# A change to a kernel

A Trainium2 kernel in raw Bass. Each change is traced through the code before it is run; then its result is given, and at the end why.

## The inputs

From the reference program:

~~~python
kernel_name = 'mk_vit_tower_postln_d1_tok_img256_r4_776b69'
~~~

The reference program's inputs, by name, type and shape:

~~~text
x: float32 [16, 3, 96, 96]
L0_tok_W: float32 [64, 768]
L0_tok_b: float32 [64]
L0_attn_Wq: float32 [64, 64]
L0_attn_Wk: float32 [64, 64]
L0_attn_Wv: float32 [64, 64]
L0_ffn_gate_w: float32 [64, 16]
L0_ffn_gate_b: float32 [16]
L0_ffn_w1: float32 [16, 64, 128]
L0_ffn_b1: float32 [16, 128]
L0_ffn_w2: float32 [16, 128, 64]
L0_ffn_b2: float32 [16, 64]
L0_ffn_gamma: float32 [64]
L0_ffn_beta: float32 [64]
~~~

## The kernel

This version passes the check below. Lines that stand in the diff are not repeated here, as marked.

~~~python
from contextlib import ExitStack
import concourse.bass as bass
from concourse import mybir
F32 = mybir.dt.float32
BF16 = mybir.dt.bfloat16
U32 = mybir.dt.uint32
ALU = mybir.AluOpType
ACT = mybir.ActivationFunctionType
AX_X = mybir.AxisListType.X
PATCH = 16
TOPK = 2
EPS = 1e-5
MASKED = -1.0e10
OTHER_IMAGE = -1.0e30
TABLES = "natural_log_exp_and_others"
WARM = 8
# ... lines 17 to 33 stand in the diff
        def sem(name):
            return ctx.enter_context(nc.semaphore(name))
        def bc(ap, shape):
            return ap.to_broadcast(shape)
        xk = sb("xk", [P, HALVES, CH, HT])
        tokwb_sb = sb("tokwb_sb", [P, CH * D + 1])
        tokw_sb = tokwb_sb[:, 0:CH * D].rearrange("p (c d) -> p c d", c=CH)
        tok_b = tokwb_sb[:, CH * D:CH * D + 1]
        small_sb = sb("small_sb", [D, small.shape[1]])
# ... lines 43 to 51 stand in the diff
        cenb = sb("cenb", [D + 1, D])
        mask = sb("mask", [TT, TT])
        iota_e = sb("iota_e", [TT, E])
        eps_t = sb("eps_t", [TT, 1])
        one_t = sb("one_t", [P, 1])
        zeros = sb("zeros", [P, 512], BF16)
        sel = sb("sel", [P, PAIRS // 2, 2, D])
        gcen = sb("gcen", [D, D])
        a2 = sb("a2", [P, 2, D])
        wv2 = sb("wv2", [P, D])
        betac = sb("betac", [TT, D])
        gate_c = sb("gate_c", [D, E])
        w1c = sb("w1c", [P, PAIRS, F])
        hT = sb("hT", [P, HALVES, HT])
        tT = sb("tT", [P, HALVES, HT])
        nsmax = sb("nsmax", [TT, HALVES, NT])
        e_sb = sb("e_sb", [TT, HALVES, NT, TT])
        ssum = sb("ssum", [TT, HALVES, NT])
        srec = sb("srec", [TT, HALVES, NT])
        vs = sb("vs", [TT, HALVES, NT, D])
        sq = sb("sq", [TT, HALVES, 3, NT, D])
        var = sb("var", [TT, HALVES, 3, NT])
        lnv = sb("lnv", [TT, HALVES, 3, NT])
        rstd = sb("rstd", [TT, HALVES, 3, NT])
        y1d = sb("y1d", [TT, HALVES, NT, 2, D])
        yb = sb("yb", [TT, HALVES, NT, D])
        y1T = sb("y1T", [P, HALVES, HT])
        top = sb("top", [TT, HALVES, NT, 8])
        topi = sb("topi", [TT, HALVES, NT, 8], U32)
        gd = sb("gd", [TT, HALVES, NT])
        gw = sb("gw", [TT, HALVES, NT, TOPK])
        gden = sb("gden", [TT, HALVES, NT])
        hot = sb("hot", [TT, HALVES, NT, TOPK, E])
        g = sb("g", [TT, HALVES, NT, 2, D])
        gT = sb("gT", [P, HALVES, HT])
        xg = sb("xg", [P, HALVES, PAIRS, HT])
        hid = sb("hid", [F, HALVES, E, HT])
        moe = sb("moe", [P, HALVES, HT])
        y3 = sb("y3", [TT, HALVES, NT, D])
        fin = sb("fin", [TT, HALVES, NT, D])
        banks = ctx.enter_context(nc.psum_tensor("banks", [P, 8, 512], F32))
        def tiles(bank, width):
            return banks[0:TT, bank, 0:NT * width].rearrange("p (t d) -> p t d", t=NT)
        p_a, p_wv, p_cgc, p_betac = banks[:, 5, 0:D], banks[:, 6, 0:D], banks[:, 7, 0:D], banks[0:TT, 7, D:2 * D]
        p_h = [banks[:, b, 0:HT] for b in (0, 4)]
        p_t = [banks[:, b, 0:HT] for b in (1, 5)]
# ... lines 98 to 104 stand in the diff
        p_gT = [banks[:, b, 0:HT] for b in (4, 7)]
# ... lines 106 to 112 stand in the diff
        zeros_ready, filled, consts, cenb_ready, g_zero, sel_ready = (
            sem(n) for n in ("zeros_ready", "filled", "consts", "cenb_ready", "g_zero", "sel_ready"))
        gcen_ready, a_psum, wv_psum, cgc_psum = (sem(n) for n in ("gcen_ready", "a_psum", "wv_psum", "cgc_psum"))
        a_ready, wv_ready, cgc_ready = sem("a_ready"), sem("wv_ready"), sem("cgc_ready")
        gate_psum, gate_ready, w1_psum, w1_ready = (
            sem(n) for n in ("gate_psum", "gate_ready", "w1_psum", "w1_ready"))
        h_psum, h_ready, t_psum, t_ready = sem("h_psum"), sem("h_ready"), sem("t_psum"), sem("t_ready")
        s_psum, smax_ready, e_ready, srec_ready = sem("s_psum"), sem("smax_ready"), sem("e_ready"), sem("srec_ready")
        v_psum, vs_ready, y_psum = sem("v_psum"), sem("vs_ready"), sem("y_psum")
        sq_ready = [sem(f"sq_ready{k}") for k in range(3)]
        var_ready = [sem(f"var_ready{k}") for k in range(3)]
        ln_ready = [sem(f"ln_ready{k}") for k in range(3)]
        rstd_ready = [sem(f"rstd_ready{k}") for k in range(3)]
        y1_ready, yb_ready, yT_psum, yT_ready = sem("y1_ready"), sem("yb_ready"), sem("yT_psum"), sem("yT_ready")
        lg_psum, top_ready, topi_ready = sem("lg_psum"), sem("top_ready"), sem("topi_ready")
        gd_ready, ge_ready, gden_ready, gw0_ready, gw_ready = (
            sem(n) for n in ("gd_ready", "ge_ready", "gden_ready", "gw0_ready", "gw_ready"))
        hot_ready, hotw_ready, g_ready, gT_psum, gT_ready = (
            sem(n) for n in ("hot_ready", "hotw_ready", "g_ready", "gT_psum", "gT_ready"))
        gb_psum, xg_ready, hid_psum, hid_ready = sem("gb_psum"), sem("xg_ready"), sem("hid_psum"), sem("hid_ready")
        moe_psum, moe_ready, cc_psum = sem("moe_psum"), sem("moe_ready"), sem("cc_psum")
        y3_ready, fin_ready, out_done = sem("y3_ready"), sem("fin_ready"), sem("out_done")
        out_v = out.rearrange("b n d -> (b n) d").rearrange("(h t p) d -> h p t d", h=HALVES, t=NT)
# ... lines 136 to 151 stand in the diff
            nc.gpsimd.memset(ident[:, :], 0.0).then_inc(filled, 1)
            nc.gpsimd.memset(mask[:, :], 0.0).then_inc(filled, 1)
            nc.gpsimd.memset(cenb[:, :], -1.0 / D).then_inc(filled, 1)
            nc.gpsimd.memset(eps_t[:, :], EPS).then_inc(consts, 1)
            nc.gpsimd.memset(one_t[:, :], 1.0).then_inc(consts, 1)
            nc.gpsimd.iota(iota_e[:, :], pattern=[[1, E]], base=0, channel_multiplier=0,
                           allow_small_or_imprecise_dtypes=True).then_inc(consts, 1)
            pool.wait_ge(filled, 4)
            nc.gpsimd.affine_select(out=cen2, in_=cen2, compare_op=ALU.not_equal, fill=1.0 - 1.0 / D,
                                    base=0, pattern=[[-1, D]], channel_multiplier=1).then_inc(filled, 1)
            nc.gpsimd.affine_select(out=mask[:, :], in_=mask[:, :], compare_op=ALU.is_gt, fill=MASKED * SCALE,
                                    base=0, pattern=[[-1, TT]], channel_multiplier=1).then_inc(filled, 1)
            nc.gpsimd.affine_select(out=ident[:, :], in_=ident[:, :], compare_op=ALU.not_equal, fill=1.0,
                                    base=0, pattern=[[-1, TT]], channel_multiplier=1).then_inc(consts, 1)
            pool.wait_ge(filled, 6)
            nc.gpsimd.affine_select(out=cen2, in_=cen2, compare_op=ALU.not_equal, fill=1.0 - 1.0 / D,
                                    base=-D, pattern=[[-1, D]], channel_multiplier=1).then_inc(consts, 1)
            nc.gpsimd.affine_select(out=mask[:, 0:N], in_=mask[:, 0:N], compare_op=ALU.is_ge, fill=OTHER_IMAGE,
                                    base=N - 1, pattern=[[0, N]], channel_multiplier=-1).then_inc(consts, 1)
            nc.gpsimd.affine_select(out=mask[:, N:TT], in_=mask[:, N:TT], compare_op=ALU.is_ge, fill=OTHER_IMAGE,
                                    base=-N, pattern=[[0, N]], channel_multiplier=1).then_inc(consts, 1)
            nc.gpsimd.affine_select(out=cenb[:, :], in_=cenb[:, :], compare_op=ALU.not_equal, fill=1.0 - 1.0 / D,
                                    base=0, pattern=[[-1, D]], channel_multiplier=1).then_inc(cenb_ready, 1)
            pool.wait_ge(cenb_ready, 1)
            nc.gpsimd.memset(cenb[D:D + 1, :], 1.0 / D).then_inc(cenb_ready, 1)
            pool.wait_ge(cenb_ready, 2)
            nc.gpsimd.memset(g[:, :, :, :, :], 0.0).then_inc(g_zero, 1)
            nc.gpsimd.memset(sel[:, :, :, :], 0.0).then_inc(sel_ready, 1)
            for r in range(2):
                pool.wait_ge(sel_ready, r + 1)
                nc.gpsimd.affine_select(out=sel[:, :, :, :], in_=sel[:, :, :, :], compare_op=ALU.not_equal, fill=1.0,
                                        base=-(D + 2) * r, pattern=[[-4, PAIRS // 2], [-1, 2], [0, D]],
                                        channel_multiplier=1).then_inc(sel_ready, 1)
        @block.scalar
        def _(act):
            def tokens(h):
                act.wait_ge(h_psum, h + 1)
                nc.scalar.activation(hT[:, h, :], p_h[h], ACT.Identity, bias=tok_b).then_inc(h_ready, 1)
            def exps(h):
                act.wait_ge(smax_ready, h + 1)
# ... lines 192 to 204 stand in the diff
            def w1_copy(k):
                act.wait_ge(w1_psum, k + 1)
                nc.scalar.copy(w1c[:, PG * k:PG * (k + 1), :].rearrange("p a f -> p (a f)"), p_w1[k]).then_inc(w1_ready, 1)
            def gate_exp(h):
                act.wait_ge(gd_ready, h + 1)
                nc.scalar.activation(gw[:, h, :, 1], gd[:, h, :], ACT.Exp).then_inc(ge_ready, 1)
            def gT_copy(h):
                act.wait_ge(gT_psum, h + 1)
                nc.scalar.copy(gT[:, h, :], p_gT[h]).then_inc(gT_ready, 1)
            def relu(h, p):
                act.wait_ge(hid_psum, h * PAIRS + p + 1)
# ... lines 216 to 233 stand in the diff
            nc.scalar.activation(a2[:, :, :], bc(p_a.unsqueeze(1), [P, 2, D]), ACT.Copy, scale=SCALE).then_inc(a_ready, 1)
            act.wait_ge(tokw_in, 16)
            tokens(0)
            exps(0)
# ... lines 238 to 281 stand in the diff
                dve.wait_ge(t_psum, h + 1)
                nc.vector.tensor_copy(tT[:, h, :], p_t[h]).then_inc(t_ready, 1)
# ... lines 284 to 299 stand in the diff
                nc.vector.tensor_tensor(y1d[:, h, :, :, :], bc(p_y[h].unsqueeze(2), shape),
                                        bc(rstd[:, h, 0, :].unsqueeze(2).unsqueeze(3), shape),
                                        ALU.mult).then_inc(y1_ready, 1)
            def y1_beta(h):
# ... lines 304 to 311 stand in the diff
                dve.wait_ge(top_ready, NT * (h + 1))
# ... lines 313 to 318 stand in the diff
                nc.vector.tensor_tensor(hot[:, h, :, :, :], bc(iota_e[:, :].unsqueeze(1).unsqueeze(1), shape),
                                        bc(topi[:, h, :, 0:TOPK].unsqueeze(3), shape),
                                        ALU.is_equal).then_inc(hot_ready, 1)
                dve.wait_ge(gden_ready, h + 1)
                nc.vector.reciprocal(gw[:, h, :, 0], gden[:, h, :]).then_inc(gw0_ready, 1)
                dve.wait_ge(gw0_ready, h + 1)
                nc.vector.tensor_tensor(gw[:, h, :, 1], gw[:, h, :, 1], gw[:, h, :, 0], ALU.mult).then_inc(gw_ready, 1)
                dve.wait_ge(gw_ready, h + 1)
                dve.wait_ge(hot_ready, h + 1)
                nc.vector.tensor_tensor(hot[:, h, :, :, :], hot[:, h, :, :, :],
                                        bc(gw[:, h, :, :].unsqueeze(3), shape), ALU.mult).then_inc(hotw_ready, 1)
                dve.wait_ge(hotw_ready, h + 1)
                dve.wait_ge(g_zero, 1)
                twice = [TT, NT, 2, E]
                nc.vector.tensor_tensor(g[:, h, :, :, 0:E], bc(hot[:, h, :, 0, :].unsqueeze(2), twice),
                                        bc(hot[:, h, :, 1, :].unsqueeze(2), twice), ALU.add).then_inc(g_ready, 1)
# ... lines 335 to 405 stand in the diff
                pe.wait_ge(x_in[h][j], 16)
                for c in range(*X_PARTS[j]):
                    half = slice(D * (c % 2), D * (c % 2 + 1))
                    mm = nc.tensor.matmul(p_h[h][half, :], tokw_sb[:, c, :], xk[:, h, c, :],
                                          start=(c < 2), stop=(c >= CH - 2))
                if j == len(X_PARTS) - 1:
                    mm.then_inc(h_psum, 1)
            def mask_scores(h):
                nc.tensor.matmul(p_s[h], ident[:, :], bc(mask[:, :].unsqueeze(1), [TT, NT, TT]),
                                 start=True, stop=False, skip_group_check=True)
            def project(h):
                pe.wait_ge(h_ready, h + 1)
                nc.tensor.matmul(p_t[h], a2[:, :, :].rearrange("p a d -> p (a d)"), hT[:, h, :],
                                 start=True, stop=True).then_inc(t_psum, 1)
            def scores(h):
                pe.wait_ge(t_ready, h + 1)
                for t in range(NT):
                    cols = slice(TT * t, TT * (t + 1))
                    mm = nc.tensor.matmul(p_s[h][:, t, :], hT[:, h, cols], tT[:, h, cols],
                                          start=False, stop=True, skip_group_check=True)
                mm.then_inc(s_psum, 1)
            def value_rows(h):
                for t in range(NT):
                    mm = nc.tensor.matmul(p_v[h][:, t, :], hT[:, h, TT * t:TT * (t + 1)], wv2[:, :],
                                          start=True, stop=True)
                mm.then_inc(v_psum, 1)
            def residual(h):
                for t in range(NT):
                    nc.tensor.matmul(p_y[h][:, t, :], hT[:, h, TT * t:TT * (t + 1)], cen2,
                                     start=(t == 0), stop=False, skip_group_check=True)
            def attend(h):
                pe.wait_ge(vs_ready, h + 1)
                for t in range(NT):
                    mm = nc.tensor.matmul(p_y[h][:, t, :], e_sb[:, h, t, :], vs[:, h, t, :],
                                          start=False, stop=True, skip_group_check=True)
                mm.then_inc(y_psum, 1)
            def y1_transpose(h):
                pe.wait_ge(y1_ready, h + 1)
                for t in range(NT):
                    mm = nc.tensor.transpose(p_yT[h][:, TT * t:TT * (t + 1)],
                                             y1d[:, h, t, :, :].rearrange("p a d -> p (a d)"), ident[:, :])
                mm.then_inc(yT_psum, 1)
            def w1_centre(k):
                for r in range(2):
                    mm = nc.tensor.matmul(p_w1[k][D * r:D * (r + 1), :], cenb[:, :],
                                          w1x_v[:, r, PG * k:PG * (k + 1), :].rearrange("k p f -> k (p f)"),
                                          start=True, stop=True)
                mm.then_inc(w1_psum, 1)
            def logits(h):
                pe.wait_ge(yT_ready, h + 1)
                for t in range(NT):
                    mm = nc.tensor.matmul(p_lg[h][:, t, :], y1T[0:D, h, TT * t:TT * (t + 1)], gate_c[:, :],
                                          start=True, stop=True)
                mm.then_inc(lg_psum, 1)
            def gates_transpose(h):
                pe.wait_ge(g_ready, h + 1)
                for t in range(NT):
                    mm = nc.tensor.transpose(p_gT[h][:, TT * t:TT * (t + 1)],
                                             g[:, h, t, :, :].rearrange("p r k -> p (r k)"), ident[:, :])
                mm.then_inc(gT_psum, 1)
            def gates_spread(h, j):
                i = h * PAIRS + 2 * j
                pe.wait_ge(gT_ready, h + 1)
                if i:
                    pe.wait_ge(xg_ready, i)
                for r in range(2):
                    rows = slice(D * r, D * (r + 1))
                    nc.tensor.matmul(p_gb[r], sel[rows, j, :, :].rearrange("k a d -> k (a d)"), gT[rows, h, :],
                                     start=True, stop=True).then_inc(gb_psum, 1)
            def gates_spread_first(p):
                pe.wait_ge(g_ready, 1)
                for t in range(NT):
                    for r in range(2):
                        e = 2 * p + r
                        mm = nc.tensor.matmul(p_gb[p][D * r:D * (r + 1), TT * t:TT * (t + 1)],
                                              bc(g[:, 0, t, 0, e:e + 1], [TT, D]), ident[:, :], start=True, stop=True)
                mm.then_inc(gb_psum, 1)
            def experts_in(h, p):
                i = h * PAIRS + p
                pe.wait_ge(xg_ready, i + 1)
                if i >= RING:
                    pe.wait_ge(hid_ready, i - RING + 1)
                for r in range(2):
                    rows = slice(D * r, D * (r + 1))
                    mm = nc.tensor.matmul(p_hid[:, 2 * (p % RING) + r, :], w1c[rows, p, :], xg[rows, h, p, :],
                                          start=True, stop=True)
                mm.then_inc(hid_psum, 1)
            def experts_out(h, p):
                pe.wait_ge(hid_ready, h * PAIRS + p + 1)
                for r in range(2):
                    e = 2 * p + r
                    mm = nc.tensor.matmul(p_moe[h][D * r:D * (r + 1), :], w2_sb[:, e, :], hid[:, h, e, :],
                                          start=(p == 0), stop=(p == PAIRS - 1))
                if p == PAIRS - 1:
# ... lines 500 to 510 stand in the diff
                for _ in range(n):
                    nc.tensor.matmul(banks[:, bank, :], zeros[:, 0:P], zeros[:, :], start=True, stop=True)
            pe.wait_ge(zeros_ready, 1)
            keep_warm(WARM, 4)
            pe.wait_ge(consts, 7)
            pe.wait_ge(small_in, 16)
            for r in range(2):
                mm = nc.tensor.matmul(p_a[D * r:D * (r + 1), :], wq, wk, start=True, stop=True)
            mm.then_inc(a_psum, 1)
            for r in range(2):
                mm = nc.tensor.matmul(p_wv[D * r:D * (r + 1), :], wv, cen2[0:D, :], start=True, stop=True)
# ... lines 522 to 531 stand in the diff
            pe.wait_ge(a_ready, 1)
            project(0)
            pe.wait_ge(wv_ready, 1)
            value_rows(0)
            scores(0)
            residual(0)
# ... lines 538 to 594 stand in the diff
            gates_spread(1, 1)
            experts_out(1, 0)
            experts_in(1, 2)
            experts_in(1, 3)
            gates_spread(1, 2)
            combine(0)
            experts_out(1, 1)
            experts_out(1, 2)
            experts_in(1, 4)
            experts_in(1, 5)
            gates_spread(1, 3)
            experts_bias(1)
            experts_out(1, 3)
            experts_out(1, 4)
            experts_in(1, 6)
            experts_in(1, 7)
            experts_out(1, 5)
# ... lines 612 to 617 stand in the diff
    from concourse.bass_utils import run_bass_kernel_spmd
    a = {k: np.asarray(v) for k, v in inputs.items()}
    x = a["x"]
    B, C, H, W = x.shape
    nh, nw = H // PATCH, W // PATCH
    D, K = a["L0_tok_W"].shape
    E, _, F = a["L0_ffn_w1"].shape
# ... lines 625 to 631 stand in the diff
    tok_b = np.pad(a["L0_tok_b"], (0, 128 - D))
# ... lines 633 to 643 stand in the diff
    args = [nc.dram_tensor(k, v.shape, mybir.dt.from_np(v.dtype), kind="ExternalInput").ap()
            for k, v in arrays.items()]
    out = nc.dram_tensor("out", (B, nh * nw, D), F32, kind="ExternalOutput").ap()
    vit_tower(nc, *args, out)
    r = run_bass_kernel_spmd(nc, [arrays], core_ids=[0])
    return r.results[0]["out"]
~~~

## The check

Each version is built for the chip and then run in the instruction-level simulator with its race detector on. The run must end, and the outputs must be finite and agree with the reference within bounds. A version can fail by a data race, a semaphore race, a deadlock, NaN or inf, wrong values, a read of memory that it has not written, or a refusal by the build. The simulator fills memory that was never written with NaN and refuses most reads of bytes that still belong to an earlier tile.

## Change 1, to the kernel above

~~~diff
--- before.py
+++ after.py
@@ -17,17 +17,17 @@
 def vit_tower(nc: bass.Bass, x_kt, tokw, small, w1x, w2, out):
     P, HALVES, CH, HT = x_kt.shape
     D = small.shape[0]
-    F, E = w2.shape[0], w2.shape[1] // D
+    F, E = w2.shape[0], w2.shape[1] // D - 1
     PAIRS = E // 2
     N = out.shape[1]
     TT = 2 * N
     NT = HT // TT
     SCALE = float(D) ** -0.5
     RING, GB = 2, 2
-    WG = 2
-    PG = PAIRS // WG
+    PG = 2
+    WG = PAIRS // PG
     assert P == 2 * D == F and NT * TT == HT and out.shape[0] * N == HALVES * HT and CH % 2 == 0
-    assert w1x.shape[0] == D + 1 and PG * F == 512
+    assert w1x.shape[0] == D + 1
     with ExitStack() as ctx:
         def sb(name, shape, dt=F32):
             return ctx.enter_context(nc.sbuf_tensor(name, shape, dt))
@@ -43,9 +43,9 @@
         w1x_sb = sb("w1x_sb", [D + 1, E * F + E])
         w1x_v = w1x_sb[:, 0:E * F].rearrange("k (r p f) -> k r p f", r=2, p=PAIRS)
         gatex = w1x_sb[:, E * F:E * F + E]
-        w2_sb = sb("w2_sb", [F, E, D])
-        wq, wk, wv, b2 = (small_sb[:, D * k:D * (k + 1)] for k in range(4))
-        gamma, beta = (small_sb[:, 4 * D + k:4 * D + k + 1] for k in range(2))
+        w2_sb = sb("w2_sb", [F, E + 1, D])
+        wq, wk, wv = (small_sb[:, D * k:D * (k + 1)] for k in range(3))
+        gamma, beta = (small_sb[:, 3 * D + k:3 * D + k + 1] for k in range(2))
         ident = sb("ident", [TT, TT])
         cc2 = sb("cc2", [P, 2, D])
         cen2, cgc2 = cc2[:, 0, :], cc2[:, 1, :]
@@ -98,7 +98,7 @@
         p_s = [tiles(b, TT) for b in (2, 6)]
         p_v = [tiles(b, D) for b in (3, 7)]
         p_gate = banks[0:D, 1, 0:E]
-        p_w1 = [banks[:, b, :] for b in (2, 3)]
+        p_w1 = [banks[:, b, 0:PG * F] for b in (3, 0, 1, 4)]
         p_y = [tiles(b, D) for b in (0, 7)]
         p_yT = [banks[:, b, 0:HT] for b in (1, 7)]
         p_lg = [tiles(b, E) for b in (2, 7)]
@@ -106,7 +106,8 @@
         p_gb = [banks[:, b, 0:HT] for b in (5, 6)]
         p_hid = banks[:, 0:4, 0:HT]
         p_moe = [banks[:, b, 0:HT] for b in (4, 7)]
-        p_cc = [tiles(b, 2 * D) for b in (4, 5)]
+        p_cc = [tiles(b, 2 * D) for b in (4, 5, 6)]
+        ENDS = ((0, 0, NT, p_cc[0]), (1, 0, NT // 2, p_cc[1]), (1, NT // 2, NT, p_cc[2]))
         X_PARTS = tuple((c, c + 2) for c in range(0, CH, 2))
         x_in = [[sem(f"x_in{h}{c}") for c in range(len(X_PARTS))] for h in range(HALVES)]
         tokw_in, small_in, w1_in, w2_in = (sem(n) for n in ("tokw_in", "small_in", "w1_in", "w2_in"))
@@ -136,16 +137,15 @@
         block = ctx.enter_context(nc.Block())
         @block.sync
         def _(sp):
-            sp.dma_start(tokwb_sb[:, :], tokw).then_inc(tokw_in, 16)
             for h in range(HALVES):
                 for j, (c0, c1) in enumerate(X_PARTS):
                     sp.dma_start(xk[:, h, c0:c1, :], x_kt[:, h, c0:c1, :]).then_inc(x_in[h][j], 16)
             sp.dma_start(w1x_sb[:, :], w1x).then_inc(w1_in, 16)
             sp.dma_start(w2_sb[:, :, :].rearrange("f e d -> f (e d)"), w2).then_inc(w2_in, 16)
-            for h in range(HALVES):
-                sp.wait_ge(fin_ready, h + 1)
-                sp.dma_start(out_v[h], fin[:, h, :, :]).then_inc(out_done, 16)
-            sp.wait_ge(out_done, 16 * HALVES)
+            for k, (h, t0, t1, _) in enumerate(ENDS):
+                sp.wait_ge(fin_ready, k + 1)
+                sp.dma_start(out_v[h][:, t0:t1, :], fin[:, h, t0:t1, :]).then_inc(out_done, 16)
+            sp.wait_ge(out_done, 16 * len(ENDS))
         @block.gpsimd
         def _(pool):
             nc.gpsimd.memset(cen2, -1.0 / D).then_inc(filled, 1)
@@ -192,13 +192,32 @@
                 for t in range(NT):
                     nc.scalar.activation(e_sb[:, h, t, :], p_s[h][:, t, :], ACT.Exp, bias=nsmax[:, h, t:t + 1],
                                          accum_out=ssum[:, h, t:t + 1]).then_inc(e_ready, 1)
-            def squares(h, k, src):
-                nc.scalar.activation(sq[:, h, k, :, :], src, ACT.Square, scale=D ** -0.5).then_inc(sq_ready[k], 1)
-            def inverse_deviation(h, k):
-                act.wait_ge(var_ready[k], h + 1)
-                nc.scalar.activation(lnv[:, h, k, :], var[:, h, k, :], ACT.Ln, bias=eps_t[:, :]).then_inc(ln_ready[k], 1)
-                act.wait_ge(ln_ready[k], h + 1)
-                nc.scalar.activation(rstd[:, h, k, :], lnv[:, h, k, :], ACT.Exp, scale=-0.5).then_inc(rstd_ready[k], 1)
+            def squares1(h):
+                act.wait_ge(y_psum, h + 1)
+                nc.scalar.activation(sq[:, h, 0, :, :], p_y[h], ACT.Square, scale=D ** -0.5).then_inc(sq_ready[0], 1)
+            def squares2(k):
+                h, t0, t1, cc = ENDS[k]
+                act.wait_ge(cc_psum, k + 1)
+                nc.scalar.activation(sq[:, h, 1, t0:t1, :], cc[:, t0:t1, 0:D], ACT.Square,
+                                     scale=D ** -0.5).then_inc(sq_ready[1], 1)
+            def squares3(k):
+                h, t0, t1, _ = ENDS[k]
+                act.wait_ge(y3_ready, k + 1)
+                nc.scalar.activation(sq[:, h, 2, t0:t1, :], y3[:, h, t0:t1, :], ACT.Square,
+                                     scale=D ** -0.5).then_inc(sq_ready[2], 1)
+            def inverse_deviation(i, k, h, t0, t1):
+                act.wait_ge(var_ready[i], k + 1)
+                nc.scalar.activation(lnv[:, h, i, t0:t1], var[:, h, i, t0:t1], ACT.Ln,
+                                     bias=eps_t[:, :]).then_inc(ln_ready[i], 1)
+                act.wait_ge(ln_ready[i], k + 1)
+                nc.scalar.activation(rstd[:, h, i, t0:t1], lnv[:, h, i, t0:t1], ACT.Exp,
+                                     scale=-0.5).then_inc(rstd_ready[i], 1)
+            def values(h):
+                act.wait_ge(srec_ready, h + 1)
+                act.wait_ge(v_psum, h + 1)
+                for t in range(NT):
+                    ins = nc.scalar.activation(vs[:, h, t, :], p_v[h][:, t, :], ACT.Copy, scale=srec[:, h, t:t + 1])
+                ins.then_inc(vs_ready, 1)
             def yT_copy(h):
                 act.wait_ge(yT_psum, h + 1)
                 nc.scalar.activation(y1T[:, h, :], p_yT[h], ACT.Identity, bias=one_t[:, :]).then_inc(yT_ready, 1)
@@ -216,18 +235,18 @@
                 slot = 2 * (p % RING)
                 nc.scalar.activation(hid[:, h, 2 * p:2 * p + 2, :], p_hid[:, slot:slot + 2, :],
                                      ACT.Relu).then_inc(hid_ready, 1)
-            def moe_copy(h):
+            def moe_copy(k):
+                h, t0, t1, _ = ENDS[k]
+                cols = slice(TT * t0, TT * t1)
                 act.wait_ge(moe_psum, h + 1)
-                nc.scalar.copy(moe[D:P, h, :], p_moe[h][D:P, :]).then_inc(moe_ready, 1)
-            def squares1(h):
-                act.wait_ge(y_psum, h + 1)
-                squares(h, 0, p_y[h])
-            def squares2(h):
-                act.wait_ge(cc_psum, h + 1)
-                squares(h, 1, p_cc[h][:, :, 0:D])
-            def squares3(h):
-                act.wait_ge(y3_ready, h + 1)
-                squares(h, 2, y3[:, h, :, :])
+                nc.scalar.copy(moe[D:P, h, cols], p_moe[h][D:P, cols]).then_inc(moe_ready, 1)
+            def inverse1(h):
+                inverse_deviation(0, h, h, 0, NT)
+            def inverse2(k):
+                inverse_deviation(1, k, *ENDS[k][0:3])
+            def inverse3(k):
+                inverse_deviation(2, k, *ENDS[k][0:3])
+            act.dma_start(tokwb_sb[:, :], tokw).then_inc(tokw_in, 16)
             act.dma_start(small_sb[:, :], small).then_inc(small_in, 16)
             nc.scalar.preload_act_table_set(TABLES)
             act.wait_ge(a_psum, 1)
@@ -238,44 +257,51 @@
             tokens(1)
             act.wait_ge(consts, 7)
             squares1(0)
-            inverse_deviation(0, 0)
+            inverse1(0)
+            exps(1)
             w1_copy(0)
-            yT_copy(0)
-            exps(1)
             gate_exp(0)
             w1_copy(1)
+            values(1)
+            w1_copy(2)
+            w1_copy(3)
+            squares1(1)
+            inverse1(1)
             gT_copy(0)
             relu(0, 0)
             relu(0, 1)
-            squares1(1)
+            yT_copy(1)
             relu(0, 2)
             relu(0, 3)
-            inverse_deviation(1, 0)
+            gate_exp(1)
             relu(0, 4)
-            yT_copy(1)
             relu(0, 5)
-            gate_exp(1)
+            gT_copy(1)
             relu(0, 6)
             relu(0, 7)
-            gT_copy(1)
             relu(1, 0)
+            relu(1, 1)
             moe_copy(0)
-            relu(1, 1)
             relu(1, 2)
             relu(1, 3)
             squares2(0)
             relu(1, 4)
-            inverse_deviation(0, 1)
+            inverse2(0)
             relu(1, 5)
             relu(1, 6)
             squares3(0)
             relu(1, 7)
-            inverse_deviation(0, 2)
+            inverse3(0)
             moe_copy(1)
+            moe_copy(2)
             squares2(1)
-            inverse_deviation(1, 1)
+            squares2(2)
+            inverse2(1)
+            inverse2(2)
             squares3(1)
-            inverse_deviation(1, 2)
+            squares3(2)
+            inverse3(1)
+            inverse3(2)
         @block.vector
         def _(dve):
             def t_copy(h):
@@ -284,16 +310,24 @@
             def softmax_max(h):
                 dve.wait_ge(s_psum, h + 1)
                 nc.vector.tensor_reduce(nsmax[:, h, :], p_s[h], AX_X, ALU.max, negate=True).then_inc(smax_ready, 1)
-            def values(h):
+            def sums_inverse(h):
                 dve.wait_ge(e_ready, NT * (h + 1))
                 nc.vector.reciprocal(srec[:, h, :], ssum[:, h, :]).then_inc(srec_ready, 1)
+            def values(h):
                 dve.wait_ge(srec_ready, h + 1)
                 dve.wait_ge(v_psum, h + 1)
                 nc.vector.tensor_tensor(vs[:, h, :, :], p_v[h], bc(srec[:, h, :].unsqueeze(2), [TT, NT, D]),
                                         ALU.mult).then_inc(vs_ready, 1)
-            def variance(h, k):
-                dve.wait_ge(sq_ready[k], h + 1)
-                nc.vector.tensor_reduce(var[:, h, k, :], sq[:, h, k, :, :], AX_X, ALU.add).then_inc(var_ready[k], 1)
+            def variance1(h):
+                dve.wait_ge(sq_ready[0], h + 1)
+                nc.vector.tensor_reduce(var[:, h, 0, :], sq[:, h, 0, :, :], AX_X, ALU.add).then_inc(var_ready[0], 1)
+            def variance(i, k):
+                h, t0, t1, _ = ENDS[k]
+                dve.wait_ge(sq_ready[i], k + 1)
+                nc.vector.tensor_reduce(var[:, h, i, t0:t1], sq[:, h, i, t0:t1, :], AX_X, ALU.add).then_inc(var_ready[i], 1)
+            def yT_copy(h):
+                dve.wait_ge(yT_psum, h + 1)
+                nc.vector.tensor_scalar(y1T[:, h, :], p_yT[h], 1.0, None, ALU.add).then_inc(yT_ready, 1)
             def norm1_out(h):
                 dve.wait_ge(rstd_ready[0], h + 1)
                 shape = [TT, NT, 2, D]
@@ -304,8 +338,7 @@
                 dve.wait_ge(y1_ready, h + 1)
                 nc.vector.tensor_tensor(yb[:, h, :, :], y1d[:, h, :, 0, :], bc(betac[:, :].unsqueeze(1), [TT, NT, D]),
                                         ALU.add).then_inc(yb_ready, 1)
-            def gates(h):
-                shape = [TT, NT, TOPK, E]
+            def gates_top(h):
                 dve.wait_ge(lg_psum, h + 1)
                 for t in range(NT):
                     nc.vector.max(top[:, h, t, :], p_lg[h][:, t, :]).then_inc(top_ready, 1)
@@ -313,6 +346,8 @@
                 nc.vector.tensor_tensor(gd[:, h, :], top[:, h, :, 1], top[:, h, :, 0], ALU.subtract).then_inc(gd_ready, 1)
                 for t in range(NT):
                     nc.vector.max_index(topi[:, h, t, :], top[:, h, t, :], p_lg[h][:, t, :]).then_inc(topi_ready, 1)
+            def gates_out(h):
+                shape = [TT, NT, TOPK, E]
                 dve.wait_ge(ge_ready, h + 1)
                 nc.vector.tensor_scalar(gden[:, h, :], gw[:, h, :, 1], 1.0, None, ALU.add).then_inc(gden_ready, 1)
                 dve.wait_ge(topi_ready, NT * (h + 1))
@@ -335,71 +370,86 @@
             def gate_tokens(h, p):
                 dve.wait_ge(gb_psum, h * PAIRS + p + 1)
                 nc.vector.tensor_tensor(xg[:, h, p, :], p_gb[p % GB], y1T[:, h, :], ALU.mult).then_inc(xg_ready, 1)
-            def moe_add(h):
+            def moe_add(k):
+                h, t0, t1, _ = ENDS[k]
+                cols = slice(TT * t0, TT * t1)
                 dve.wait_ge(moe_psum, h + 1)
-                nc.vector.tensor_tensor(moe[0:D, h, :], p_moe[h][0:D, :], y1T[0:D, h, :], ALU.add).then_inc(moe_ready, 1)
-            def norm2_out(h):
-                dve.wait_ge(rstd_ready[1], h + 1)
+                nc.vector.tensor_tensor(moe[0:D, h, cols], p_moe[h][0:D, cols], y1T[0:D, h, cols],
+                                        ALU.add).then_inc(moe_ready, 1)
+            def norm2_out(k):
+                h, t0, t1, cc = ENDS[k]
+                dve.wait_ge(rstd_ready[1], k + 1)
                 dve.wait_ge(yb_ready, h + 1)
-                for t in range(NT):
-                    ins = nc.vector.scalar_tensor_tensor(out=y3[:, h, t, :], in0=p_cc[h][:, t, D:2 * D],
+                for t in range(t0, t1):
+                    ins = nc.vector.scalar_tensor_tensor(out=y3[:, h, t, :], in0=cc[:, t, D:2 * D],
                                                          scalar=rstd[:, h, 1, t:t + 1], in1=yb[:, h, t, :],
                                                          op0=ALU.mult, op1=ALU.add)
                 ins.then_inc(y3_ready, 1)
-            def norm3_out(h):
-                dve.wait_ge(rstd_ready[2], h + 1)
-                nc.vector.tensor_tensor(fin[:, h, :, :], y3[:, h, :, :],
-                                        bc(rstd[:, h, 2, :].unsqueeze(2), [TT, NT, D]), ALU.mult).then_inc(fin_ready, 1)
+            def norm3_out(k):
+                h, t0, t1, _ = ENDS[k]
+                dve.wait_ge(rstd_ready[2], k + 1)
+                nc.vector.tensor_tensor(fin[:, h, t0:t1, :], y3[:, h, t0:t1, :],
+                                        bc(rstd[:, h, 2, t0:t1].unsqueeze(2), [TT, t1 - t0, D]),
+                                        ALU.mult).then_inc(fin_ready, 1)
             nc.vector.memset(zeros[:, :], 0.0).then_inc(zeros_ready, 1)
             dve.wait_ge(small_in, 16)
             dve.wait_ge(consts, 7)
             nc.vector.tensor_scalar(gcen[:, :], cen2[0:D, :], gamma, None, ALU.mult).then_inc(gcen_ready, 1)
             dve.wait_ge(wv_psum, 1)
             nc.vector.tensor_copy(wv2[:, :], p_wv).then_inc(wv_ready, 1)
+            t_copy(0)
+            softmax_max(0)
+            sums_inverse(0)
+            values(0)
             dve.wait_ge(cgc_psum, 1)
             nc.vector.tensor_copy(cgc2, p_cgc).then_inc(cgc_ready, 1)
             nc.vector.tensor_copy(betac[:, :], p_betac).then_inc(cgc_ready, 1)
-            t_copy(0)
-            softmax_max(0)
-            values(0)
-            variance(0, 0)
+            variance1(0)
             t_copy(1)
             dve.wait_ge(gate_psum, 1)
             nc.vector.tensor_copy(gate_c[:, :], p_gate).then_inc(gate_ready, 1)
             norm1_out(0)
             softmax_max(1)
-            gates(0)
+            yT_copy(0)
+            gates_top(0)
+            sums_inverse(1)
+            gates_out(0)
             gate_tokens(0, 0)
+            variance1(1)
             gate_tokens(0, 1)
-            values(1)
+            norm1_out(1)
             gate_tokens(0, 2)
             gate_tokens(0, 3)
-            variance(1, 0)
+            gates_top(1)
             gate_tokens(0, 4)
             gate_tokens(0, 5)
-            norm1_out(1)
+            gates_out(1)
+            dve.wait_ge(cgc_ready, 2)
+            y1_beta(0)
             gate_tokens(0, 6)
             gate_tokens(0, 7)
-            dve.wait_ge(cgc_ready, 2)
-            y1_beta(0)
-            gates(1)
+            y1_beta(1)
             for p in range(4):
                 gate_tokens(1, p)
             moe_add(0)
             gate_tokens(1, 4)
             gate_tokens(1, 5)
-            variance(0, 1)
+            variance(1, 0)
             gate_tokens(1, 6)
             gate_tokens(1, 7)
             norm2_out(0)
-            y1_beta(1)
-            variance(0, 2)
+            variance(2, 0)
             norm3_out(0)
             moe_add(1)
+            moe_add(2)
             variance(1, 1)
+            variance(1, 2)
             norm2_out(1)
-            variance(1, 2)
+            norm2_out(2)
+            variance(2, 1)
+            variance(2, 2)
             norm3_out(1)
+            norm3_out(2)
         @block.tensor
         def _(pe):
             def embed(h, j):
@@ -500,11 +550,12 @@
                     mm.then_inc(moe_psum, 1)
             def experts_bias(h):
                 pe.wait_ge(gT_ready, h + 1)
-                nc.tensor.matmul(p_moe[h][0:D, :], b2, gT[0:D, h, :], start=False, stop=False)
-            def combine(h):
-                pe.wait_ge(moe_ready, 2 * (h + 1))
-                for t in range(NT):
-                    mm = nc.tensor.matmul(p_cc[h][:, t, :], moe[:, h, TT * t:TT * (t + 1)],
+                nc.tensor.matmul(p_moe[h][0:D, :], w2_sb[:, E, :], gT[:, h, :], start=False, stop=False)
+            def combine(k):
+                h, t0, t1, cc = ENDS[k]
+                pe.wait_ge(moe_ready, 2 * (k + 1))
+                for t in range(t0, t1):
+                    mm = nc.tensor.matmul(cc[:, t, :], moe[:, h, TT * t:TT * (t + 1)],
                                           cc2[:, :, :].rearrange("p a d -> p (a d)"), start=True, stop=True)
                 mm.then_inc(cc_psum, 1)
             def keep_warm(n, bank):
@@ -522,10 +573,6 @@
             mm.then_inc(wv_psum, 1)
             pe.wait_ge(tokw_in, 16)
             embed(0, 0)
-            pe.wait_ge(gcen_ready, 1)
-            for r in range(2):
-                nc.tensor.matmul(p_cgc[D * r:D * (r + 1), :], cen2[0:D, :], gcen[:, :], start=True, stop=True)
-            nc.tensor.matmul(p_betac, bc(beta, [D, TT]), cen2[0:D, :], start=True, stop=True).then_inc(cgc_psum, 1)
             embed(0, 1)
             embed(0, 2)
             mask_scores(0)
@@ -538,57 +585,60 @@
             embed(1, 0)
             embed(1, 1)
             embed(1, 2)
-            mask_scores(1)
+            pe.wait_ge(gcen_ready, 1)
+            for r in range(2):
+                nc.tensor.matmul(p_cgc[D * r:D * (r + 1), :], cen2[0:D, :], gcen[:, :], start=True, stop=True)
+            nc.tensor.matmul(p_betac, bc(beta, [D, TT]), cen2[0:D, :], start=True, stop=True).then_inc(cgc_psum, 1)
             attend(0)
             project(1)
             pe.wait_ge(w1_in, 16)
             pe.wait_ge(cenb_ready, 2)
             nc.tensor.matmul(p_gate, cenb[:, :], gatex, start=True, stop=True).then_inc(gate_psum, 1)
+            mask_scores(1)
+            scores(1)
             pe.wait_ge(cgc_ready, 2)
             value_rows(1)
-            scores(1)
-            w1_centre(0)
             pe.wait_ge(gate_ready, 1)
             y1_transpose(0)
-            keep_warm(2, 0)
-            pe.wait_ge(w1_ready, 1)
+            w1_centre(0)
             logits(0)
             w1_centre(1)
-            keep_warm(8, 0)
-            gates_spread_first(0)
-            pe.wait_ge(e_ready, 2 * NT)
-            gates_transpose(0)
-            gates_spread_first(1)
-            pe.wait_ge(w1_ready, 2)
-            experts_in(0, 0)
-            experts_in(0, 1)
+            w1_centre(2)
+            w1_centre(3)
+            keep_warm(3, 5)
             pe.wait_ge(vs_ready, 2)
             residual(1)
             attend(1)
+            gates_spread_first(0)
+            pe.wait_ge(e_ready, 2 * NT)
+            gates_spread_first(1)
+            pe.wait_ge(w1_ready, WG)
+            gates_transpose(0)
+            experts_in(0, 0)
+            experts_in(0, 1)
             pe.wait_ge(sel_ready, 3)
             gates_spread(0, 1)
+            y1_transpose(1)
             pe.wait_ge(w2_in, 16)
-            pe.wait_ge(gT_ready, 1)
             experts_out(0, 0)
             experts_in(0, 2)
             experts_in(0, 3)
+            logits(1)
             gates_spread(0, 2)
             experts_out(0, 1)
             experts_out(0, 2)
             experts_in(0, 4)
             experts_in(0, 5)
-            y1_transpose(1)
             gates_spread(0, 3)
-            experts_bias(0)
             experts_out(0, 3)
             experts_out(0, 4)
-            logits(1)
+            gates_transpose(1)
             experts_in(0, 6)
             experts_in(0, 7)
-            gates_transpose(1)
+            gates_spread(1, 0)
+            experts_bias(0)
             experts_out(0, 5)
             experts_out(0, 6)
-            gates_spread(1, 0)
             experts_out(0, 7)
             experts_in(1, 0)
             experts_in(1, 1)
@@ -612,6 +662,7 @@
             experts_out(1, 6)
             experts_out(1, 7)
             combine(1)
+            combine(2)
 def kernel(**inputs):
     import numpy as np
     import concourse.bacc as bacc
@@ -625,7 +676,7 @@
     tokens = B * nh * nw
     ch = K // 128
     xt = x.reshape(B, C, nh, PATCH, nw, PATCH).transpose(1, 3, 5, 0, 2, 4).reshape(ch, 128, 2, tokens // 2)
-    b2 = np.pad(a["L0_ffn_b2"], ((0, D - E), (0, 0)))
+    b2 = np.pad(a["L0_ffn_b2"], ((0, F - E), (0, 0)))
     w1 = a["L0_ffn_w1"].reshape(E // 2, 2, D, F).transpose(2, 1, 0, 3).reshape(D, E * F)
     b1 = a["L0_ffn_b1"].reshape(E // 2, 2, F).transpose(1, 0, 2).reshape(1, E * F)
     tokw = a["L0_tok_W"].T.reshape(ch, 128, D).transpose(1, 0, 2).reshape(128, ch * D)
@@ -633,11 +684,11 @@
     arrays = {
         "x_kt": xt.transpose(1, 2, 0, 3),
         "tokw": np.concatenate([tokw, tok_b[:, None]], axis=1),
-        "small": np.concatenate([a["L0_attn_Wq"], a["L0_attn_Wk"], a["L0_attn_Wv"], b2,
+        "small": np.concatenate([a["L0_attn_Wq"], a["L0_attn_Wk"], a["L0_attn_Wv"],
                                  a["L0_ffn_gamma"][:, None], a["L0_ffn_beta"][:, None]], axis=1),
         "w1x": np.concatenate([np.concatenate([w1, b1], axis=0),
                                np.concatenate([a["L0_ffn_gate_w"], a["L0_ffn_gate_b"][None]], axis=0)], axis=1),
-        "w2": a["L0_ffn_w2"].transpose(1, 0, 2).reshape(F, E * D),
+        "w2": np.concatenate([a["L0_ffn_w2"].transpose(1, 0, 2).reshape(F, E * D), b2], axis=1),
     }
     arrays = {k: np.ascontiguousarray(v) for k, v in arrays.items()}
     nc = bacc.Bacc("TRN2", target_bir_lowering=False, num_devices=1)
~~~

### Trace

1. The hunks, in order.
- Sizes: `E` loses 1, because `w2` gains D columns. `PG = 2`, `WG = 4`.
- `w2_sb` becomes [F, E+1, D]; `b2` leaves `small`, so gamma and beta sit at 3D and 3D+1.
- `p_w1` uses banks 3, 0, 1, 4, 256 columns each. `p_cc` uses 4, 5, 6. `ENDS` cuts half 1 into two token groups.
- Sync: the `tokw` load leaves; three output DMAs replace two.
- Scalar: `values(1)` arrives; `squares2`, `squares3`, `inverse2`, `inverse3` and `moe_copy` go per `ENDS` entry; new order.
- Vector: `sums_inverse` is split from `values`, gates are split in two, `yT_copy(0)` arrives, `moe_add`, `norm2_out` and `norm3_out` go per entry; new order.
- Tensor: `p_cgc` is moved, bias contracts over 128 rows, `combine` goes per entry; new order.
- Host: `b2` is padded to F rows and appended to `w2`.

2. Shapes. PAIRS is 8 (the calls use p up to 7), so E = 16, and the old `PG * F == 512` with PG = 4 gives F = 128, D = 64. `w2` has 17·64 columns, and 17 − 1 = 16 agrees. `small` is concatenated Wq, Wk, Wv, gamma, beta, matching 3D + k. `w2_sb[:, E, :]` is [128, 64] and `gT[:, h, :]` has 128 rows. Does the second gate copy in rows 64 to 79 double the bias? `b2` is padded with F − E zero rows, so only rows 0 to 15 count, and the rest of `g` is memset to zero. The bias is issued after `experts_out(h, 0)` started the group. Values agree.

3. The moved load. `act.dma_start(tokwb_sb...)` raises `tokw_in` by 16; both `act.wait_ge(tokw_in, 16)` and the tensor wait follow. No wait precedes it on the scalar queue. Nothing blocks it.

4. PSUM reuse along the tensor queue, early part.
- `project(1)`, bank 5: `p_a` was read before `a_ready`, already waited.
- Gate, bank 1: `t_copy(0)` precedes `t_ready` 1, waited in `scores(0)`.
- `mask_scores(1)`, bank 6: `wv_ready` waited.
- `value_rows(1)`, bank 7: `cgc_ready` 2 waited.
- `w1_centre(0)`, bank 3: `p_v[0]` was read before `vs_ready` 1, waited in `attend(0)`.
- `logits(0)`, bank 2: `exps(0)` precedes `srec`, then `vs_ready` 1.
- `w1_centre(1)`, bank 0: `y1_ready` 1 covers `norm1_out(0)`, itself after `squares1(0)`.
- `w1_centre(2)`, bank 1: `yT_ready` 1 waited in `logits(0)`.
- `w1_centre(3)`, bank 4: `h_ready` 2 waited.
- `keep_warm(3, 5)`: `t_ready` 2 waited in `scores(1)`.

All those reads are finished in time.

5. The middle part. `residual(1)` on bank 7 follows `vs_ready` 2, raised after the last scalar read of `p_v[1]`. `gates_spread_first(1)` on bank 6 follows `e_ready` 2·NT. `gates_transpose(0)` on bank 4 follows `w1_ready` 4. `experts_in(0, 1)` takes banks 2 and 3: `g_ready` 1 comes after `topi_ready`, so bank 2 is read out. `y1_transpose(1)`, `logits(1)`, `gates_transpose(1)` and `p_moe[1]` share bank 7, guarded in turn by `y1_ready` 2, `yT_ready` 2, `g_ready` 2 and `gT_ready` 2. Each guard stands before its write.

6. Does the new order close a cycle? Scalar `values(1)` needs `srec_ready` 2; vector gives it after `gates_top(0)`, which needs `logits(0)`, which tensor issues before its `vs_ready` 2 wait. `inverse1(1)` needs `variance1(1)`, behind `gate_tokens(0, 0)`, which needs `gates_spread_first(0)`, issued after `attend(1)`; that needs only `values(1)`. `gates_top(1)` needs `logits(1)`, after `experts_in(0, 3)`, which needs `xg_ready` 4, given before it. No cycle appears.

7. Semaphores now raised by two engines. `yT_ready`: vector raises it to 1, scalar to 2, the latter only after `y1_transpose(1)`, queued behind the wait in `logits(0)`. `vs_ready`: the scalar increment needs `srec_ready` 2, issued on vector after `values(0)`, and `v_psum` 2, after `attend(0)`. Neither value has two sources.

8. `moe_ready` has two sources too: scalar `moe_copy(k)` and vector `moe_add(k)`, one increment each. `combine(k)` waits `moe_ready, 2 * (k + 1)`. For k = 0: both wait `moe_psum` 1. Could `moe_copy(1)` supply the second count? It waits `moe_psum` 2, raised by `experts_out(1, 7)`, queued after `combine(0)`. So 2 can only mean copy 0 plus add 0.

9. For k = 1 and 2: `h, t0, t1, _ = ENDS[k]` gives h = 1 for both, so `moe_copy(1)`, `moe_copy(2)`, `moe_add(1)` and `moe_add(2)` all wait the same `moe_psum` ≥ 2. The scalar queue has `moe_copy(1)` then `moe_copy(2)` with nothing between. The count starts at 2. Scalar alone can bring it to 3, then 4. `combine(1)` waits for 4. So 4 can be met by copy 1 + copy 2, by copy 1 + add 1, or by add 1 + add 2.

10. Does anything force `moe_add(1)` before `moe_copy(2)`? Vector runs `norm3_out(0)` first, which waits `rstd_ready[2]` 1 from scalar `inverse3(0)`, just before `moe_copy(1)`. That edge delays vector, not scalar. Scalar has no wait on vector between `inverse3(0)` and `moe_copy(2)`. The Trainium skill's overview page says engines run independently and meet only through semaphores. So the order is open, and after copies 1 and 2 alone `combine(1)` reads `moe[0:64, 1, ...]` while `moe_add(1)` is still unordered with it. Before the change there was one copy and one add for half 1, and 4 required both.

11. The remaining tail. `combine(2)` waits 6, which needs all six. `p_cc[1]` and `p_cc[2]` in banks 5 and 6 follow `xg_ready` 16, so `gate_tokens(1, 7)` is done. `moe_copy` and `moe_add` share bank 7 on partitions 64 to 127 and 0 to 63; the skill's PSUM page says different quadrants of one bank do not collide. `cc_psum`, `y3_ready`, `fin_ready`, `sq_ready` and `var_ready` each have one engine raising them in `ENDS` order. `out_done` is awaited only at its full total of 48.

12. Weighing. One fault stands: the wait for `moe_ready` 4 can be met by different increments on unordered queues. The unordered read of `moe` is its consequence, and wrong values would be a further one. The ambiguity exists on every schedule and sits at the wait, before the read, so a semaphore race is forecast, with a data race on `moe` the next likely label.

Verdict before the run: it fails with a semaphore race (chance of passing: 7 in 100).

### Result

The version failed with a semaphore race.

~~~text
SemaphoreRace: PE (I-709) waits for semaphore $172 moe_ready >= 4, which can be met by DVE (I-385) (incremented it to 3), DVE (I-387) (incremented it to 4) and also by Activation (I-218) (incremented it to 5), Activation (I-220) (incremented it to 6): on hardware the wait may pass after either.
~~~

## Trying a fix

Steps 9 and 10: in the message, DVE I-385 and I-387 are `moe_add(1)` and `moe_add(2)`, Activation I-218 and I-220 are `moe_copy(1)` and `moe_copy(2)`, and PE I-709 is the wait in `combine(1)`. The repair must count each engine separately.

~~~diff
--- before.py
+++ after.py
@@ -133,4 +133,5 @@
         gb_psum, xg_ready, hid_psum, hid_ready = sem("gb_psum"), sem("xg_ready"), sem("hid_psum"), sem("hid_ready")
         moe_psum, moe_ready, cc_psum = sem("moe_psum"), sem("moe_ready"), sem("cc_psum")
+        moe_copied = sem("moe_copied")
         y3_ready, fin_ready, out_done = sem("y3_ready"), sem("fin_ready"), sem("out_done")
         out_v = out.rearrange("b n d -> (b n) d").rearrange("(h t p) d -> h p t d", h=HALVES, t=NT)
@@ -240,5 +241,5 @@
                 cols = slice(TT * t0, TT * t1)
                 act.wait_ge(moe_psum, h + 1)
-                nc.scalar.copy(moe[D:P, h, cols], p_moe[h][D:P, cols]).then_inc(moe_ready, 1)
+                nc.scalar.copy(moe[D:P, h, cols], p_moe[h][D:P, cols]).then_inc(moe_copied, 1)
             def inverse1(h):
                 inverse_deviation(0, h, h, 0, NT)
@@ -554,5 +555,6 @@
             def combine(k):
                 h, t0, t1, cc = ENDS[k]
-                pe.wait_ge(moe_ready, 2 * (k + 1))
+                pe.wait_ge(moe_ready, k + 1)
+                pe.wait_ge(moe_copied, k + 1)
                 for t in range(t0, t1):
                     mm = nc.tensor.matmul(cc[:, t, :], moe[:, h, TT * t:TT * (t + 1)],
~~~

`moe_ready` now counts only vector adds and `moe_copied` only scalar copies, each raised in `ENDS` order. Both waits at k + 1 therefore require copy k and add k, whichever engine leads. One semaphore is added, and no wait gains a dependency that closes a cycle. The other two-source counts, `yT_ready` and `vs_ready`, are ordered through the tensor queue. A fault hidden behind this first report remains the main risk, a small one. Chance of passing: 90 in 100.

The patched version passed the check.

The run confirms that one counter per engine removes the reported race, and that no second fault hid behind it in the simulator; the patched version was not run on a chip. The patch cures the fault and keeps the split of half 1: `combine(1)` need not wait for copy 2 or add 2. Counting each engine separately was not the only repair, as the try has it: waiting for `moe_ready` 6 in `combine(1)` would also have been safe, but would have held it for copy 2 and add 2.

## Why change 1 failed

The deciding rule comes from the message and the code: a count that different sets of unordered increments can reach does not say which of them have come. A wait for at least a count races with an uncounted increment that can take the place of a counted one in reaching the count and is ordered neither after the wait nor after the counted increments.

In the passing kernel, half 1 had one copy and one add, and the awaited count was the total of all four increments. No other set could meet it.

A chip could be harmed: in the reported order, with both adds first, nothing holds `combine(1)` until `moe[D:P, 1, ...]` is written, and the overview skill page says engines meet only through semaphores. Wrong sums there were not run.

The trace in hindsight. The forecast was right. Step 9 decided it by listing the three ways to reach the count; the message shows the third, two adds. Step 10 works through copies finishing first. The reported run had the adds first, so the exposed rows there are D to P, the copies' half.

The result shows one of the orders that step 10 left open; by the message, hardware may take either. It agrees with the base count of 2 from steps 8 and 9. The patched version keeps the orders argued in steps 4 to 7 and 11 and shows no second fault. The trace named the dependent read of `moe`, which the separate waits also order.

To carry over. When work that two engines signal on one shared semaphore is split into more pieces, check whether one engine's later piece can supply the count meant for the other engine's earlier piece. A wait on an intermediate total is free of this race if every increment that it does not count is ordered after the wait or after the increments that it counts.
